# A change to a kernel

A Trainium2 kernel in raw Bass. Each change is traced through the code before it is run; then its result is given, and at the end why.

## The inputs

From the reference program:

~~~python
kernel_name = 'mk_audio_tower_d1_tok_audfeat256_r4_620835'
~~~

The reference program's inputs, by name, type and shape:

~~~text
x: float32 [128, 64, 750]
L0_tok_w: float32 [1, 64]
L0_tok_b: float32 [1]
L0_attn_Q: float32 [8, 32, 64]
L0_attn_K: float32 [8, 32, 64]
L0_attn_VO: float32 [8, 64, 64]
L0_ffn_hl_w: float32 [4, 16, 64]
L0_ffn_hl_b: float32 [4, 16]
L0_ffn_wq: float32 [4, 4, 16, 16]
L0_ffn_wk: float32 [4, 16, 16]
L0_ffn_wv: float32 [4, 16, 16]
L0_ffn_gate_w: float32 [4, 4, 64]
L0_ffn_gate_b: float32 [4, 4]
L0_ffn_ln_g: float32 [16]
L0_ffn_ln_b: float32 [16]
L0_ffn_fc1_w: float32 [16, 16]
L0_ffn_fc1_b: float32 [16]
L0_ffn_fc2_w: float32 [16, 16]
L0_ffn_fc2_b: float32 [16]
L0_ffn_fnorm_g: float32 [16]
L0_ffn_fnorm_b: float32 [16]
L0_ffn_fgate_w: float32 [4, 64]
~~~

## The kernel

This version passes the check below. Parts that the changes do not touch are left out, as marked.

~~~python
from contextlib import ExitStack
import concourse.bass as bass
from concourse import mybir
F32 = mybir.dt.float32
BF16 = mybir.dt.bfloat16
ALU = mybir.AluOpType
ACT = mybir.ActivationFunctionType
AX = mybir.AxisListType
NBATCH, NFEAT, NTIME = 128, 64, 750
KW = 8
NTOK = -(-NTIME // KW)
TP = 96
HEADS, RANK = 8, 32
NH, NE, HD = 4, 4, 16
# ... lines 15 to 21 stand in the diff
    return not isinstance(m, int) or 0 <= m < total
def bcast(ap, axis, n):
    ap = ap.unsqueeze(axis)
    shape = list(ap.shape)
    shape[axis] = n
    return ap.broadcast_to(shape)
def audio_tower(nc, x, tok_w, tok_b, attn_q, attn_k, attn_vo, hl_w, hl_b, wq, wk, wv, gate_w, gate_b,
                ln_g, ln_b, fc1_w, fc1_b, fc2_w, fc2_b, fnorm_g, fnorm_b, fgate_w, out):
    with ExitStack() as ctx:
        def sb(name, shape, dt=F32):
            return ctx.enter_context(nc.sbuf_tensor(name, shape, dt))
        def sem(name):
            return ctx.enter_context(nc.semaphore(name))
        psum = ctx.enter_context(nc.psum_tensor("psum", [128, 8, 512], F32))
        ident_w = sb("ident_w", [128, 128])
        ident = ident_w[:, :]
        neg_half = sb("neg_half", [128, 16])
        eps_c = sb("eps_c", [128, 16])
        tokb = sb("tokb", [128, 1])
        g_w = sb("g_w", [128, 2, 128])
        vo_w = sb("vo_w", [128, HEADS // 2, NFEAT])
# ... lines 43 to 48 stand in the diff
        pool_own = sem("pool_own")
        picked = sem("picked")
        consts_ready = sem("consts_ready")
        tok_loaded = sem("tok_loaded")
        attn_loaded = sem("attn_loaded")
        NPAIR = NBATCH // 2
        GP = 4
        NSLOT = 12
        GQ = GP // 2
        NCH = 6
        tw = sb("tw", [128, 62])
        pick = sb("pick", [128, 2, 32])
        tok_m = sb("tok_m", [128, 16])
        tok_mb = sb("tok_mb", [128, 16])
# ... lines 63 to 86 left out
        ln_bn = sb("ln_bn", [128, NJ, 6])
        ln_mv = sb("ln_mv", [128, NJ, 2])
        ln_ve = sb("ln_ve", [128, NJ])
        ln_rs = sb("ln_rs", [128, NJ])
        spot = sb("spot", [1, 1])
        xc = sb("xc", [128, NJ, NFEAT])
        xn = sb("xn", [128, 4, NJ, 2, NFEAT])
        xT = sb("xT", [128, 2, 4, TP])
        kp = sb("kp", [128, 2, 4, HP, TP])
        mx = sb("mx", [128, NT, 2, HP])
        pl = sb("pl", [128, NT, 2, HP])
        pr = sb("pr", [128, NT, 2, HP])
        pu = sb("pu", [128, NT, 2, HP, TP])
# ... lines 100 to 106 stand in the diff
        GC = NH * HD + NH + NH * NE
        gx = sb("gx", [128, NE, GC])
        gam = sb("gam", [128, 2, HD])
        bet = sb("bet", [128, 2, 2 * HD])
        fc1 = sb("fc1", [128, 128])
        fc2 = sb("fc2", [128, 96])
        wfg = sb("wfg", [128, NH, NFEAT])
        hm = sb("hm", [128, NJ, NH, NFEAT])
        causA = sb("causA", [128, 4, QB], BF16)
        causB = sb("causB", [128, NE, QB], BF16)
        l3_bn = sb("l3_bn", [128, NJ, 6])
        l3_mv = sb("l3_mv", [128, NJ, 2])
        l3_ve = sb("l3_ve", [128, NJ])
# ... lines 120 to 151 left out
        hxm = sb("hxm", [128, 256])
        ft = sb("ft", [128, NJ * NFEAT])
        fl = sb("fl", [128, NJ, NH])
        fe = sb("fe", [128, NJ, NH])
        fm = sb("fm", [128, NJ])
        fs = sb("fs", [128, NJ])
        fr = sb("fr", [128, NJ])
        ho = sb("ho", [128, 2, NJ * NFEAT])
        with ExitStack() as early:
            def first_use(name, shape):
                return early.enter_context(nc.sbuf_tensor(name, shape, F32))
            q_w = first_use("q_w", [RANK, HEADS, NFEAT])
            k_w = first_use("k_w", [RANK, HEADS, NFEAT])
# ... lines 165 to 172 stand in the diff
        ff_loaded = sem("ff_loaded")
        bias_in = sem("bias_in")
        tok_scored = sem("tok_scored")
        tok_shifted = sem("tok_shifted")
        tok_exped = sem("tok_exped")
        tok_normed = sem("tok_normed")
        tok_turned = sem("tok_turned")
        tok_ready = sem("tok_ready")
        g_made = sem("g_made")
        g_ready = sem("g_ready")
        w_split = sem("w_split")
        w_made = sem("w_made")
        w_read = sem("w_read")
        w_made2 = sem("w_made2")
        w_read2 = sem("w_read2")
        x_filled = sem("x_filled")
        x_scaled = sem("x_scaled")
# ... lines 190 to 285 left out
            return psum[:, bank:bank + NH, 0:NE * QB * (j + 1)].rearrange("p n (e u) -> p n e u", e=NE)
        def CT(bank):
            return psum[:, bank, :].rearrange("p (e c) -> p e c", e=NE)
        block = ctx.enter_context(nc.Block())
        @block.sync
        def _(sp):
            def load(n):
                for p in (2 * n, 2 * n + 1):
                    sp.dma_start(xs[:, p % NSLOT, 0:NTIME], x_pairs[p]).then_inc(x_loaded[p % NSLOT], 16)
            for n in range(4):
                load(n)
            sp.dma_start(q_w[:, :, :], attn_q.rearrange("h r d -> r h d")).then_inc(attn_loaded, 16)
            sp.dma_start(k_w[:, :, :], attn_k.rearrange("h r d -> r h d")).then_inc(attn_loaded, 16)
# ... lines 299 to 304 stand in the diff
                sp.dma_start(dst, src, allow_slow_non_contiguous=True).then_inc(ff_loaded, 16)
            sp.wait_ge(zeroed3, 6)
            for n in range(NH):
# ... lines 308 to 324 stand in the diff
            slow(gam[:, 0, :], ln_g.partition_broadcast(128))
            for i in range(2):
                slow(bet[:, 0, HD * i:HD * i + HD], ln_b.partition_broadcast(128))
            slow(gam[:, 1, :], fnorm_g.partition_broadcast(128))
            for i in range(2):
                slow(bet[:, 1, HD * i:HD * i + HD], fnorm_b.partition_broadcast(128))
            def move_v(p):
                sp.dma_start(vb[64:128, p, :, :, :], va[0:64, p, :, :, :]).then_inc(v_moved[p], 16)
                for n in range(1, NH):
                    sp.dma_start(vc[QB * n:QB * n + QB, p, :, :], va[0:QB, p, n, :, :]).then_inc(v_moved[p], 16)
            def store(g, p):
                quad = out[4 * g:4 * g + 4] if isinstance(g, int) else out[bass.ds(4 * g, 4)]
                for b in range(4 if g < NQUAD - 1 else 2):
                    sp.dma_start(quad[b, 0:2 * QB, :].rearrange("(j t) f -> t j f", j=2),
                                 ho[QB * b:QB * b + QB, p, 0:2 * NFEAT].rearrange("t (j f) -> t j f", j=2)).then_inc(out_done[p], 16)
                    sp.dma_start(quad[b, 2 * QB:NTOK, :],
                                 ho[QB * b:QB * b + NTOK - 2 * QB, p, 2 * NFEAT:3 * NFEAT]).then_inc(out_done[p], 16)
            def quad(q):
                for v in range(4):
                    g = 4 * q + v
                    if exists(g - 2, 26):
                        sp.wait_ge(x_filled, 3 * g - 3)
                        load(g - 2 + 6)
                    if exists(g - 4, NQUAD):
                        sp.wait_ge(f_vc, g - 3)
                        move_v(v % 2)
                    if exists(g - 10, NQUAD):
                        if exists(g - 10, TAIL):
                            sp.wait_ge(ho_made, 3 * g - 27)
                        if TAIL <= g - 10 < NQUAD:
                            sp.wait_ge(ho_made_late, 3 * g - 114)
                        store(g - 10, v % 2)
            for q in range(-1, 12):
                quad(q)
            for p in range(2):
# ... lines 360 to 377 stand in the diff
                pool.memset(pick[:, par, 16 * par:16 * par + 16], 1.0).then_inc(picked, 1)
            pool.wait_ge(picked, 2)
            for par in range(2):
                k = pick[:, par, 16 * par:16 * par + 16]
                pool.affine_select(out=k, in_=k, compare_op=ALU.is_ge, fill=0.0, base=0,
                                   pattern=[[-KW, 16]], channel_multiplier=1).then_inc(picked, 1)
            pool.wait_ge(picked, 4)
            for par in range(2):
                k = pick[:, par, 16 * par:16 * par + 16]
                pool.affine_select(out=k, in_=k, compare_op=ALU.is_ge, fill=0.0, base=KW - 1,
                                   pattern=[[KW, 16]], channel_multiplier=-1).then_inc(picked, 1)
            pool.memset(causA[:, :, :], 0.0).then_inc(causal_set, 1)
            pool.memset(causB[:, :, :], 0.0).then_inc(causal_set, 1)
# ... lines 391 to 398 left out
            def ln_power(g):
                pool.tensor_tensor(ln_ve[:, :], ln_mv[:, :, 1], eps_c[:, 12:12 + NJ], ALU.add).then_inc(ln_rstd, 1)
                pool.wait_ge(ln_rstd, 2 * g + 1)
                pool.tensor_tensor(ln_rs[:, :], ln_ve[:, :], neg_half[:, 0:NJ], ALU.pow).then_inc(ln_rstd, 1)
            def ln_apply(g, r):
                pool.tensor_tensor(xc[:, :, :], hj[:, g % HRING:g % HRING + 1, :].rearrange("p o (j f) -> p (o j) f", j=NJ), bcast(ln_mv[:, :, 0], 2, NFEAT),
                                   ALU.subtract).then_inc(ln_done, 1)
                pool.wait_ge(ln_done, 2 * g + 1)
                for a in range(2):
                    ins = pool.tensor_tensor(xn[:, r, :, a, :], xc[:, :, :], bcast(ln_rs[:, :], 2, NFEAT), ALU.mult)
                ins.then_inc(ln_done, 1)
            def norm_p(j):
                p = pu[:, j, :, :, 0:NTOK].rearrange("p a b u -> p (a b) u")
                pool.tensor_tensor(p, p, bcast(pr[:, j, :, :].rearrange("p a b -> p (a b)"), 2, NTOK),
                                   ALU.mult).then_inc(at_normed, 1)
            def power3(g):
                pool.tensor_tensor(l3_ve[:, :], l3_mv[:, :, 1], eps_c[:, 12:12 + NJ], ALU.add).then_inc(ln3_rstd, 1)
# ... lines 416 to 420 left out
            def gate_scale(p):
                pool.tensor_tensor(gn[:, :, :, :].rearrange("p j e (n x) -> p (j e) n x", n=NH),
                                   oc[:, p, :, :, 68:84].rearrange("p j e (n x) -> p (j e) n x", n=NH),
                                   bcast(r3[:, :, :, :].rearrange("p j e n -> p (j e) n"), 3, NE), ALU.mult).then_inc(g_scaled, 1)
            def gate_weight(g):
                pool.tensor_tensor(gw[:, :, :, :], ge[:, :, :, :].rearrange("p j n e -> p j e n"),
                                   bcast(gr[:, :, :], 2, NE), ALU.mult).then_inc(g_weight, 1)
# ... lines 428 to 430 left out
            def gate_mul(p):
                for j in range(NJ):
                    ins = pool.tensor_tensor(op[:, j, :, 0:NE].rearrange("p (n d) e -> p e n d", n=NH),
                                             oc[:, p, j, :, 0:64].rearrange("p e (n d) -> p e n d", n=NH),
                                             bcast(gw[:, j, :, :], 3, HD), ALU.mult)
                ins.then_inc(g_mul, 1)
            def norm_power(g, k, rstd):
                pool.tensor_tensor(st[:, k, 2, :], st[:, k, 1, :], eps_c[:, 0:NJ * NH], ALU.add).then_inc(rstd, 1)
                pool.wait_ge(rstd, 2 * g + 1)
                pool.tensor_tensor(st[:, k, 3, :], st[:, k, 2, :], neg_half[:, 0:NJ * NH], ALU.pow).then_inc(rstd, 1)
            def scale(k, mul):
                y = yc[:, k, :].rearrange("p (a d) -> p a d", d=HD)
                pool.tensor_tensor(y, y, bcast(st[:, k, 3, :], 2, HD), ALU.mult).then_inc(mul, 1)
            def norm_affine(g, k, done, order, dst):
                y = yc[:, k, :].rearrange("p (a d) -> p a d", d=HD)
                pool.tensor_tensor(y, y, bcast(gam[:, k, :], 1, NJ * NH), ALU.mult).then_inc(done, 1)
                pool.wait_ge(done, 2 * g + 1)
                y = yc[:, k, :].rearrange("p (" + order + " c) -> p " + order + " c", c=32, h=2)
                pool.tensor_tensor(dst, y,
                                   bcast(bcast(bet[:, k, :], 1, y.shape[2]), 1, y.shape[1]), ALU.add).then_inc(done, 1)
            def residual():
                z = ft[:, :].rearrange("p (h c) -> p h c", h=2)
                pool.tensor_tensor(z, z, fx[:, :, 0:96], ALU.add).then_inc(z_made, 1)
            def head_mul(p):
                pool.tensor_tensor(hm[:, :, :, :], bcast(fo[:, p, :].rearrange("p (j f) -> p j f", j=NJ), 2, NH), bcast(wfg[:, :, :], 1, NJ),
                                   ALU.mult).then_inc(hm_made, 1)
            def finish(g, p, half):
                pool.tensor_tensor(fe[:, :, :], fe[:, :, :], bcast(fr[:, :], 2, NH), ALU.mult).then_inc(ho_made, 1)
                pool.wait_ge(ho_made, 3 * g + 1)
                o = fo[:, p, :].rearrange("p (a d) -> p a d", d=HD)
                pool.tensor_tensor(o, o, bcast(fe[:, :, :].rearrange("p j n -> p (j n)"), 2, HD), ALU.mult).then_inc(ho_made, 1)
# ... lines 462 to 464 left out
                pool.tensor_tensor(ho[:, p, :], fo[:, p, :], hj[:, g % HRING, :], ALU.add).then_inc(ho_made, 1)
# ... lines 466 to 525 left out
        def _(pe):
            def turn(n, f, bank):
                for i in range(4):
                    pair, c = (f, i) if f < 2 else (i // 2, 4 + i % 2)
                    mm = pe.transpose(x_bank(bank)[:, 128 * i:128 * i + 128],
                                      xs[:, (2 * n + pair) % NSLOT, 128 * c:128 * c + 128], ident)
                mm.then_inc(x_filled, 1)
            def tok_score(n, bank):
                for h in range(GQ):
                    for p in (2 * h, 2 * h + 1):
                        slot = (2 * n + p) % NSLOT
                        pe.wait_ge(x_loaded[slot], 16 * ((2 * n + p) // NSLOT) + 16)
                        for c in range(4):
                            pe.matmul(tok_S(bank)[32 * c:32 * c + 32, :], tw[:, 30 - 2 * p:62 - 2 * p],
                                      xs[:, slot, 128 * c:128 * c + 128], start=(p == 0), stop=False)
                    i = 2 * GQ + h
                    for f in range(2):
                        slot = (2 * n + 2 * h + f) % NSLOT
                        for e in range(2):
                            k = 2 * f + e
                            mm = pe.matmul(tok_S(bank)[32 * k:32 * k + 32, :], tw[:, 30 - 2 * i:62 - 2 * i],
# ... lines 547 to 549 left out
                for par in range(2):
                    for b in range(4):
                        mm = pe.matmul(x_outj(bank)[32 * b:32 * b + 32, :].rearrange("p (j f) -> p j f", j=3), pick[:, par, :],
                                       xt[:, n % 2, b // 2, par::2, b % 2, :], start=(par == 0), stop=(par == 1))
                mm.then_inc(x_pooled, 1)
            def tok_turn(bank):
                pe.transpose(tok_P(bank), tok_e[:, :, :].rearrange("p w k -> p (w k)"), ident).then_inc(tok_turned, 1)
            def make_g(bank):
                pe.wait_ge(attn_loaded, 16 * 4)
                for half in range(2):
                    for i in range(2):
                        for par in range(2):
                            hd = 2 * (2 * i + half) + par
                            mm = pe.matmul(psum[64 * half:64 * half + 64, bank, 64 * (2 * i + par):64 * (2 * i + par) + 64],
# ... lines 564 to 570 stand in the diff
                        mm = pe.matmul(psum[0:HD, bank, c:c + HD], wk_s[:, n, :], wq_s[:, n, e, :], start=True, stop=True)
                mm.then_inc(w_made, 1)
# ... lines 573 to 589 stand in the diff
                    mm = pe.transpose(psum[:, bank, 128 * j:128 * j + 128], xn[:, r, j, :, :].rearrange("p a f -> p (a f)"), ident)
                mm.then_inc(at_turned, 1)
            def project(p, i, low, high):
                for half in range(2):
                    rows = slice(64 * half, 64 * half + 64)
                    mm = pe.matmul(psum[:, (low, high)[half], 0:4 * TP], g_w[rows, i, :], xT[rows, p, :, :].rearrange("p b t -> p (b t)"),
                                   start=True, stop=True)
                mm.then_inc(at_pa if i == 0 else at_pb, 1)
            def score(p, j, low, high):
                for b in range(4):
                    for par in range(2):
                        rows = slice(64 * par, 64 * par + 64)
                        mm = pe.matmul(psum[TB * b:TB * b + TB, (low, high)[par], 0:HP * NTOK],
# ... lines 603 to 619 left out
            def give_out(bank):
                for j in range(NT):
                    for half in range(2):
                        rows = slice(64 * half, 64 * half + 64)
                        mm = pe.matmul(psum[rows, bank, NFEAT * j:NFEAT * j + NFEAT], oT[rows, j, :, :].rearrange("p b t -> p (b t)"),
                                       ident[rows, 64 * half:64 * half + 64], start=True, stop=True)
                mm.then_inc(at_out, 1)
            def front_turn(bank):
                for j in range(NJ):
                    mm = pe.transpose(psum[:, bank, 128 * j:128 * j + 128], xn3[:, j, :, :].rearrange("p a f -> p (a f)"), ident)
# ... lines 630 to 633 left out
            def front_pair(k, low, high):
                front_k(0, wsx[:, :, :].rearrange("p n d -> p (n d)") if k == 0 else aq[:, 1, :, :].rearrange("p n d -> p (n d)"), low)
                front_k(1, aq[:, 0 if k == 0 else 2, :, :].rearrange("p n d -> p (n d)"), high).then_inc(f_ka if k == 0 else f_kb, 1)
            def front_last(low, high):
                front_k(0, aq[:, 3, :, :].rearrange("p n d -> p (n d)"), low)
                for b in range(4):
                    mm = pe.matmul(psum[0:TP, high, 64 * b:64 * b + 64], x3T[64:128, b, :],
                                   wtok[64:128, 0, :, :].rearrange("k n d -> k (n d)"), start=True, stop=True)
                mm.then_inc(f_kc, 1)
            def front_resid(bank):
                for b in range(4):
                    for j in range(NJ):
                        for n in range(NH):
                            c = NFEAT * j + HD * n
                            mm = pe.matmul(psum[QB * b:QB * b + QB, bank, c:c + HD], x3T[0:64, n, QB * j:QB * j + QB], wtok[0:64, 1, n, :],
# ... lines 649 to 664 left out
            def turn_p3(f, bank):
                j = ORDER[PT_J[f]]
                for e in range(NE):
                    if j == 2:
                        src, rows = pu3[2][:, e, f, :], TP
                    elif j == 1:
                        n, a = 2 * (f - 4) + e // 2, e % 2
                        src, rows = pu3[1][:, n, 2 * a:2 * a + 2, :].rearrange("p e u -> p (e u)"), 128
                    else:
                        src, rows = pu3[0][:, e, :, :].rearrange("p n u -> p (n u)"), 128
                    mm = pe.transpose(psum[0:rows, bank, 128 * e:128 * e + 128], src, ident)
# ... lines 676 to 701 left out
            def turn_rest(src, bank, done):
                for h in range(2):
                    mm = pe.transpose(psum[:, bank, 128 * h:128 * h + 128], src[:, h, :], ident)
# ... lines 705 to 711 left out
            def quad(q):
                for v in range(4):
# ... lines 714 to 724 left out
                    if exists(g - 4, NQUAD):
                        pe.wait_ge(c_guarded, 3 * g - 9)
                        if exists(g + 1, NQUAD):
                            pe.wait_ge(x_scaled, 3 * g + 5)
# ... lines 729 to 749 left out
                    if exists(g + 1, NQUAD):
# ... lines 751 to 756 left out
                        elif exists(g, NQUAD):
                            pe.wait_ge(x_scaled, 3 * g + 3)
# ... lines 759 to 768 left out
                    if exists(g - 3, NQUAD):
# ... lines 770 to 774 left out
                        else:
                            pe.wait_ge(x_scaled, 3 * g + 5)
# ... lines 777 to 795 left out
                    if exists(g + 1, NQUAD):
                        pe.wait_ge(x_scaled, 3 * g + 6)
# ... lines 798 to 876 left out
                    if exists(g + 2, NQUAD):
# ... lines 878 to 881 left out
                        elif exists(g + 1, NQUAD):
                            pe.wait_ge(x_scaled, 3 * g + 4)
# ... lines 884 to 896 left out
                    if exists(g - 1, NQUAD):
                        pe.wait_ge(at_oT, g)
                        give_out(4)
                    if exists(g - 2, NQUAD):
                        if exists(g, NQUAD):
                            pe.wait_ge(at_exped, 3 * g + 2)
                        else:
                            pe.wait_ge(t_made, g - 5)
                        if exists(g + 2, NQUAD):
                            pe.wait_ge(x_scaled, 3 * g + 7)
                        else:
                            pe.wait_ge(c_guarded, 3 * g - 8)
                        score3(v % 2, 0, 0)
# ... lines 910 to 915 stand in the diff
                        if exists(g - 1, NQUAD):
                            pe.wait_ge(at_added, g)
                        elif exists(g, NQUAD):
                            pe.wait_ge(at_xT, g + 1)
                        turn_x((v + 1) % 4, 4)
                    if exists(g - 3, NQUAD):
                        pe.wait_ge(c_guarded, 3 * g - 7)
                        turn_p3(5, 7)
                        if exists(g, NQUAD):
                            pe.wait_ge(at_exped, 3 * g + 3)
                        else:
                            pe.wait_ge(c_copied, 3 * g - 10)
                        turn_p3(4, 5)
# ... lines 929 to 956 left out
                            pe.wait_ge(p_copied, 7 * g - 17)
                        mix3((v + 1) % 2, 1, 4, 5)
                    if exists(g + 2, NQUAD):
                        if exists(g - 5, NQUAD):
                            pe.wait_ge(r1_fxc, g - 4)
                        elif exists(g - 3, NQUAD):
                            pe.wait_ge(p_copied, 7 * g - 15)
                        elif exists(g, NQUAD):
                            pe.wait_ge(at_exped, 3 * g + 1)
                        elif exists(g + 1, NQUAD):
                            pe.wait_ge(x_scaled, 3 * g + 5)
                        turn(g + 2, 0, 7)
            for q in range(-1, 12):
# ... lines 970 to 975 stand in the diff
                act.activation(tok_pT[:, n // GQ % 2, :], tok_P(bank), ACT.Copy).then_inc(tok_ready, 1)
            def store_h(n, bank):
                act.activation(hj[:, n % HRING, :], x_outj(bank), ACT.Copy).then_inc(h_pooled, 1)
            def copy_g(bank):
# ... lines 980 to 992 stand in the diff
            def copy_k(p, hp, bank):
                act.activation(kp[:, p, :, hp, :], psum[:, bank, 0:4 * TP].rearrange("p (b t) -> p b t", b=4),
                               ACT.Copy).then_inc(at_q, 1)
            def exp_s(j, low, high):
                for par in range(2):
                    for hp in range(HP):
                        ins = act.activation(pu[:, j, par, hp, 0:NTOK], psum[:, (low, high)[par], NTOK * hp:NTOK * hp + NTOK], ACT.Exp,
                                             bias=mx[:, j, par, hp:hp + 1], scale=-1.0, accum_out=pl[:, j, par, hp:hp + 1])
                ins.then_inc(at_exped, 1)
            def copy_cT(b, bank):
                act.activation(cT[:, :, :, b, :].rearrange("p h j t -> p j h t"),
                               psum[:, bank, 0:HP * TP].rearrange("p (j h t) -> p j h t", j=NT, h=HP), ACT.Copy).then_inc(
                    at_cT, 1)
            def copy_oT(bank):
                act.activation(oT[:, :, :, :].rearrange("p j b t -> p (j b t)"), psum[:, bank, 0:NT * 64], ACT.Copy).then_inc(at_oT, 1)
# ... lines 1008 to 1013 left out
            def front_xT(bank):
                act.activation(x3T[:, :, :].rearrange("p b (j t) -> p j b t", j=NJ),
                               psum[:, bank, 0:NJ * 128].rearrange("p (j b t) -> p j b t", j=NJ, b=4), ACT.Copy).then_inc(f_xT, 1)
            def front_sxT(p, bank):
                act.activation(sxT[:, p, :, :].rearrange("p j (b t) -> p j b t", b=4),
                               psum[:, bank, 0:NJ * 128].rearrange("p (b j t) -> p j b t", j=NJ, b=4), ACT.Copy).then_inc(f_sxT, 1)
            def front_kp(p, e, bank):
                act.activation(kp3[:, p, e, :, :].rearrange("p b t -> p (b t)"), psum[:, bank, 0:NJ * 128],
                               ACT.Copy).then_inc(f_kp, 1)
            def front_res(bank):
                act.activation(op[:, :, :, NE].rearrange("p j c -> p (j c)"), psum[:, bank, 0:NJ * NFEAT], ACT.Copy).then_inc(f_resid, 1)
            def front_vc(p, bank):
                act.activation(va[0:TP, p, :, :, 0:HD].rearrange("k n b d -> k b n d"),
                               psum[0:TP, bank, 0:256].rearrange("k (b n d) -> k b n d", b=4, n=NH), ACT.Copy).then_inc(f_vc, 1)
# ... lines 1028 to 1033 left out
            def copy_c(p, i, bank):
                act.activation(oc[:, p, ORDER[i], :, :].rearrange("p e c -> p (e c)"), psum[:, bank, 0:NE * GC],
                               ACT.Copy).then_inc(c_copied, 1)
            def copy_fxT(bank):
                act.activation(fxT[:, :], psum[:, bank, 0:256], ACT.Copy).then_inc(r1_fxc, 1)
# ... lines 1039 to 1178 left out
        def _(dve):
            def soft_tok(n, bank):
# ... lines 1181 to 1184 left out
                dve.tensor_scalar(tok_mb[:, :], tok_m[:, :], tokb[:, :], None, ALU.add).then_inc(tok_biased, 1)
                dve.wait_ge(tok_biased, G + 1)
                dve.scalar_tensor_tensor(out=tok_e[:, :, :], in0=s, scalar=tokb[:, :], in1=bcast(tok_mb[:, :], 2, KW),
                                         op0=ALU.add, op1=ALU.subtract).then_inc(tok_shifted, 1)
            def norm_tok(n):
                G = n // GQ
                dve.tensor_reduce(tok_l[:, :], tok_e[:, :, :], AX.X, ALU.add).then_inc(tok_summed, 1)
# ... lines 1192 to 1194 left out
                dve.tensor_tensor(tok_e[:, :, :], tok_e[:, :, :], bcast(tok_r[:, :], 2, KW), ALU.mult).then_inc(tok_normed, 1)
            def scale_x(n, f, bank):
                Q, pT_ = n % GQ, tok_pT[:, n // GQ % 2, :]
                i = 2 * Q + f if f < 2 else 2 * GQ + Q
                w = pT_.rearrange("p (k r) -> p k r", r=32)[:, :, 2 * i:2 * i + 2]
                if f < 2:
                    dve.tensor_tensor(xt[:, n % 2, f, 0:4, :, :], x_bank(bank).rearrange("p (k two f) -> p k two f", k=4, two=2),
                                      bcast(w, 3, NFEAT), ALU.mult).then_inc(x_scaled, 1)
                else:
                    w = pT_.rearrange("p (c e r) -> p c e r", c=2, r=32)[:, :, :, 2 * i:2 * i + 2]
                    for c in range(2):
                        ins = dve.tensor_tensor(xt[:, n % 2, c, 4:6, :, :],
                                                x_bank(bank)[:, 256 * c:256 * c + 256].rearrange("p (e two f) -> p e two f", e=2, two=2),
# ... lines 1208 to 1218 stand in the diff
            dve.memset(fc2[:, :], 0.0).then_inc(zeroed3, 1)
            dve.memset(aq[:, :, :, :], 0.0).then_inc(zeroed3, 1)
            dve.memset(wsx[:, :, :], 0.0).then_inc(zeroed3, 1)
            dve.memset(fx[:, :, 96:128], 0.0).then_inc(zeroed3, 1)
            dve.memset(va[:, :, :, :, HD:32], 1.0).then_inc(zeroed4, 1)
            dve.memset(xn3[:, :, :, 0:1], 1.0).then_inc(zeroed4, 1)
            dve.wait_ge(zeroed3, 6)
            dve.memset(wsx[0:1, :, HD:32], 1.0).then_inc(zeroed4, 1)
            dve.memset(wsx[NFEAT:NFEAT + 1, :, HD:32], 1.0).then_inc(zeroed4, 1)
            dve.memset(fx[:, :, 96:97], 1.0).then_inc(zeroed4, 1)
            dve.memset(fc1[96:97, 96:97], 1.0).then_inc(zeroed4, 1)
            dve.wait_ge(pool_own, 1)
# ... lines 1231 to 1237 stand in the diff
                                  -1.0 / HD, None, ALU.add).then_inc(gx_set, 1)
            dve.memset(pu[:, :, :, :, NTOK:TP], 0.0).then_inc(zeroed4, 1)
            dve.wait_ge(tok_loaded, 16 * 3)
            def ln_stats(g):
                for j in range(NJ):
                    ins = dve.bn_stats(ln_bn[:, j, :], hj[:, g % HRING:g % HRING + 1, NFEAT * j:NFEAT * j + NFEAT].rearrange("p o f -> p (o f)"))
                ins.then_inc(ln_stat, 1)
                dve.wait_ge(ln_stat, 2 * g + 1)
                dve.memset(spot[:, :], 0.0)
                for j in range(NJ):
                    ins = dve.bn_aggr(ln_mv[:, j, :], ln_bn[:, j, :])
                ins.then_inc(ln_stat, 1)
            def least(g, j, low, high):
# ... lines 1251 to 1259 left out
            def add_out(g, bank):
                r = hj[:, g % HRING:g % HRING + 1, :].rearrange("p o c -> p (o c)")
                dve.tensor_tensor(r, psum[:, bank, 0:NJ * NFEAT], r, ALU.add).then_inc(at_added, 1)
# ... lines 1263 to 1271 left out
            def soft(g, i, bank):
# ... lines 1273 to 1277 left out
                dve.tensor_tensor(p, S3(j, bank), bcast(mx3[:, i, :, :], 3, QB * (j + 1)),
                                  ALU.subtract).then_inc(shifted, 1)
            def guard(p, i, bank, high=None):
# ... lines 1281 to 1283 left out
                dve.scalar_tensor_tensor(out=ct3[:, i, :, :], in0=bcast(sxT[:, p, ORDER[i], :], 1, NE), scalar=0.0, in1=mixed,
# ... lines 1285 to 1288 left out
            def gate_shift(g):
                dve.tensor_reduce(gl[:, :, :], gn[:, :, :, :].rearrange("p j e c -> p j c e"), AX.X, ALU.add).then_inc(g_shifted, 1)
# ... lines 1291 to 1294 left out
                dve.tensor_tensor(l, l, bcast(gm[:, :], 2, NE), ALU.subtract).then_inc(g_shifted, 1)
            def gate_sum(g):
                dve.tensor_reduce(gs[:, :], ge[:, :, :, :].rearrange("p j n e -> p (j n) e"), AX.X, ALU.add).then_inc(g_inv, 1)
                dve.wait_ge(g_inv, 2 * g + 1)
                dve.reciprocal(gr[:, :, :].rearrange("p j n -> p (j n)"), gs[:, :]).then_inc(g_inv, 1)
            def centre(g):
                y = ft[:, :].rearrange("p (a d) -> p a d", d=HD)
                dve.tensor_reduce(st[:, 1, 0, :], y, AX.X, ALU.add).then_inc(z_cent, 1)
                dve.wait_ge(z_cent, 2 * g + 1)
                dve.scalar_tensor_tensor(out=yc[:, 1, :].rearrange("p (a d) -> p a d", d=HD), in0=bcast(st[:, 1, 0, :], 2, HD),
                                         scalar=-1.0 / HD, in1=y, op0=ALU.mult, op1=ALU.add).then_inc(z_cent, 1)
            def mix_experts(g):
                dve.tensor_reduce(yc[:, 0, :], op[:, :, :, :].rearrange("p j c e -> p (j c) e"), AX.X, ALU.add).then_inc(y_cent, 1)
            def variance(k, eps):
                dve.tensor_reduce(st[:, k, 1, :], ysq[:, k, :].rearrange("p (a d) -> p a d", d=HD), AX.X, ALU.add).then_inc(eps, 1)
            def norm_affine_late(g, k, done, order, dst):
                y = yc[:, k, :].rearrange("p (a d) -> p a d", d=HD)
                dve.tensor_tensor(y, y, bcast(gam[:, k, :], 1, NJ * NH), ALU.mult).then_inc(done, 1)
                dve.wait_ge(done, 2 * (g - TAIL) + 1)
                y = yc[:, k, :].rearrange("p (" + order + " c) -> p " + order + " c", c=32, h=2)
                dve.tensor_tensor(dst, y,
                                   bcast(bcast(bet[:, k, :], 1, y.shape[2]), 1, y.shape[1]), ALU.add).then_inc(done, 1)
            def residual_late():
                z = ft[:, :].rearrange("p (h c) -> p h c", h=2)
                dve.tensor_tensor(z, z, fx[:, :, 0:96], ALU.add).then_inc(z_made_late, 1)
            def head_mul_late(p):
                dve.tensor_tensor(hm[:, :, :, :], bcast(fo[:, p, :].rearrange("p (j f) -> p j f", j=NJ), 2, NH), bcast(wfg[:, :, :], 1, NJ),
                                   ALU.mult).then_inc(hm_made_late, 1)
            def finish_late(g, p, half):
                dve.tensor_tensor(fe[:, :, :], fe[:, :, :], bcast(fr[:, :], 2, NH), ALU.mult).then_inc(ho_made_late, 1)
                dve.wait_ge(ho_made_late, 3 * (g - TAIL) + 1)
                o = fo[:, p, :].rearrange("p (a d) -> p a d", d=HD)
                dve.tensor_tensor(o, o, bcast(fe[:, :, :].rearrange("p j n -> p (j n)"), 2, HD), ALU.mult).then_inc(ho_made_late, 1)
                dve.wait_ge(ho_made_late, 3 * (g - TAIL) + 2)
                dve.wait_ge(out_done[p], 8 * 16 * half)
                dve.tensor_tensor(ho[:, p, :], fo[:, p, :], hj[:, g % HRING, :], ALU.add).then_inc(ho_made_late, 1)
            def scale_late(k, mul):
                y = yc[:, k, :].rearrange("p (a d) -> p a d", d=HD)
                dve.tensor_tensor(y, y, bcast(st[:, k, 3, :], 2, HD), ALU.mult).then_inc(mul, 1)
# ... lines 1334 to 1340 left out
            def head_reduce():
                dve.tensor_reduce(fl[:, :, :], hm[:, :, :, :], AX.X, ALU.add).then_inc(fl_made, 1)
            def head_shift(g):
                dve.tensor_reduce(fm[:, :], fl[:, :, :], AX.X, ALU.max).then_inc(fl_shifted, 1)
                dve.wait_ge(fl_shifted, 2 * g + 1)
                dve.tensor_tensor(fl[:, :, :], fl[:, :, :], bcast(fm[:, :], 2, NH), ALU.subtract).then_inc(fl_shifted, 1)
            def head_sum(g):
                dve.tensor_reduce(fs[:, :], fe[:, :, :], AX.X, ALU.add).then_inc(fl_inv, 1)
                dve.wait_ge(fl_inv, 2 * g + 1)
                dve.reciprocal(fr[:, :], fs[:, :]).then_inc(fl_inv, 1)
            def quad(q):
                for v in range(4):
# ... lines 1353 to 1368 left out
                        dve.wait_ge(tok_scored, ((g + 2) // 2) + 1)
                        soft_tok(g + 2, 2)
                    if exists(g - 1, NQUAD):
                        dve.wait_ge(at_scored, 3 * g)
                        least(g - 1, 2, 5, 6)
                    if TAIL <= g - 6 < NQUAD:
                        dve.wait_ge(y_rstd, 2 * g - 10)
                        scale_late(0, y_mul_late)
                    if exists(g + 1, NQUAD):
                        dve.wait_ge(x_filled, 3 * g + 4)
                        dve.wait_ge(tok_ready, ((g + 1) // 2) + 1)
                        scale_x(g + 1, 2, 3)
                    if exists(g - 4, NQUAD):
# ... lines 1382 to 1388 stand in the diff
                    if exists(g - 1, NQUAD):
                        dve.wait_ge(at_exped, 3 * g - 1)
                        sums(g - 1, 1)
                    if exists(g - 2, NQUAD):
                        dve.wait_ge(at_added, g - 1)
                        stats3(g - 2)
                    if exists(g - 3, NQUAD):
                        dve.wait_ge(s_scored, 3 * g - 8)
                        soft(g - 3, 0, 0)
                    if TAIL <= g - 6 < NQUAD:
                        if TAIL <= g - 6 < NQUAD:
                            dve.wait_ge(y_mul_late, g - 34)
                        if TAIL <= g - 7 < NQUAD:
# ... lines 1402 to 1480 left out
                            dve.wait_ge(z_mul_late, g - 35)
                        if TAIL <= g - 9 < NQUAD:
                            dve.wait_ge(ho_made_late, 3 * g - 111)
                        norm_affine_late(g - 7, 1, fo_made_late, "h j", fo[:, (v + 1) % 2, :].rearrange("p (j h c) -> p h j c", j=NJ, h=2))
                    if exists(g - 3, NQUAD):
                        dve.wait_ge(p_mixed, 3 * g - 8)
                        guard((v + 1) % 2, 2, 3)
                    if exists(g, NQUAD):
                        dve.wait_ge(at_scored, 3 * g + 2)
                        least(g, 1, 0, 1)
                    if TAIL <= g - 6 < NQUAD:
                        dve.wait_ge(t_made, g - 5)
                        residual_late()
# ... lines 1494 to 1499 stand in the diff
                            dve.wait_ge(ho_made_late, 3 * g - 111)
                        head_sum(g - 8)
            for q in range(-1, 12):
                quad(q)
_INS = ["x", "L0_tok_w", "L0_tok_b", "L0_attn_Q", "L0_attn_K", "L0_attn_VO", "L0_ffn_hl_w", "L0_ffn_hl_b",
        "L0_ffn_wq", "L0_ffn_wk", "L0_ffn_wv", "L0_ffn_gate_w", "L0_ffn_gate_b", "L0_ffn_ln_g", "L0_ffn_ln_b",
        "L0_ffn_fc1_w", "L0_ffn_fc1_b", "L0_ffn_fc2_w", "L0_ffn_fc2_b", "L0_ffn_fnorm_g", "L0_ffn_fnorm_b",
        "L0_ffn_fgate_w"]
def kernel(**inputs):
    import numpy as np
    import concourse.bacc as bacc
    from concourse.bass_utils import run_bass_kernel_spmd
    nc = bacc.Bacc("TRN2", target_bir_lowering=False, num_devices=1)
# ... lines 1513 to 1521 left out
~~~

## The check

Each version is built for the chip and then run in the instruction-level simulator with its race detector on. The run must end, and the outputs must be finite and agree with the reference within bounds. A version can fail by a data race, a semaphore race, a deadlock, NaN or inf, wrong values, a read of memory that it has not written, or a refusal by the build. The simulator fills memory that was never written with NaN and refuses most reads of bytes that still belong to an earlier tile. The race detector takes semaphore waits and drains, with what follows from them, as order. Queue order serves between TensorE's matmuls and transposes, except in the row-tile case below; on another engine it does not order a compute instruction's write after an earlier compute instruction's read, whatever the distance. It also counts as data races, when nothing orders them, two engines on one PSUM bank and 32-partition quadrant, reads included; two matmuls from different row tiles of one tiling mode into one bank and quadrant; and two Pool instructions in which different Q7 cores both read or both write the same 16 partitions, the cores being counted from each operand's start partition. A wait on an engine's compute instruction covers its earlier compute instructions. Most reads of SBUF or PSUM bytes last written under another tensor's name are refused, padding included.

## Change 1, to the kernel above

~~~diff
--- before.py
+++ after.py
@@ -15,7 +15,8 @@
 QB = 32
 EPS_LN, EPS_FF = 1e-5, 1e-8
 MASKED = -1.0e30
-FF_LOADS = 16 * (6 * NH + 35)
+FF_LOADS = 16 * (5 * NH + 31)
+W_LOADS = 16 * (NH + 4)
 def positive(v):
     return not isinstance(v, int) or v > 0
 def exists(m, total):
@@ -43,6 +44,9 @@
         HRING = 10
         hj = sb("hj", [128, HRING, 3 * NFEAT])
         zeroed = sem("zeroed")
+        tw_zeroed = sem("tw_zeroed")
+        w_loaded = sem("w_loaded")
+        mw_set = sem("mw_set")
         zeroed2 = sem("zeroed2")
         zeroed3 = sem("zeroed3")
         zeroed4 = sem("zeroed4")
@@ -100,7 +104,6 @@
         pT = sb("pT", [128, NT, 2, HP, NT, TB])
         cT = sb("cT", [128, HP, NT, 4, TB])
         oT = sb("oT", [128, NT, 2, TB])
-        cen = sb("cen", [HD, HD])
         aq = sb("aq", [128, NE, NH, 32])
         wsx = sb("wsx", [128, NH, 32])
         wtok = sb("wtok", [128, 2, NH, HD])
@@ -165,8 +168,7 @@
             whl = first_use("whl", [HD, NH, NFEAT + 1])
             wq_s = first_use("wq_s", [HD, NH, NE, HD])
             wk_s = first_use("wk_s", [HD, NH, HD])
-            wvT = first_use("wvT", [HD, NH, HD])
-            m_s = first_use("m_s", [HD, NH, NE, HD])
+            mw = first_use("mw", [HD, NH, 112])
             whl2 = first_use("whl2", [HD, NH, 2, NFEAT])
         pu3 = [sb("pu3_0", [128, NE, NH, QB]), sb("pu3_1", [128, NH, NE, 2 * QB]), sb("pu3_2", [128, NE, NH, 3 * QB])]
         pT3 = [sb("pT3_0", [128, 1, NE, 4, QB]), sb("pT3_1", [128, 2, NE, 4, QB]), sb("pT3_2", [TP, NH, NE, 4, QB])]
@@ -299,6 +301,14 @@
             for par in range(2):
                 sp.dma_start(vo_w[64 * par:64 * par + 64, :, :],
                                attn_vo.rearrange("(hp par) d e -> par d hp e", par=2)[par]).then_inc(attn_loaded, 16)
+            def first(dst, src):
+                sp.dma_start(dst, src, allow_slow_non_contiguous=True).then_inc(w_loaded, 16)
+            first(whl[:, :, 0:NFEAT], hl_w.rearrange("n d h -> d n h"))
+            first(whl[:, :, NFEAT], hl_b.rearrange("n d -> d n"))
+            first(wq_s[:, :, :, :], wq.rearrange("n e o d -> o n e d"))
+            first(wk_s[:, :, :], wk.rearrange("n o d -> o n d"))
+            for n in range(NH):
+                first(mw[:, n, 64:80], wv[n].rearrange("o d -> d o"))
             for n in range(4, 6):
                 load(n)
             def slow(dst, src):
@@ -308,17 +318,12 @@
                 for e in range(NE):
                     slow(gx[32 * n:32 * n + HD, e, 68 + NE * n:68 + NE * n + NE],
                          gate_w[n, :, HD * e:HD * e + HD].rearrange("x d -> d x"))
-                slow(wvT[:, n, :], wv[n].rearrange("o d -> d o"))
             for k in range(2 * NJ):
                 rows = slice(HD * k, HD * k + HD)
                 slow(fc1[rows, rows], fc1_w.rearrange("o i -> i o"))
                 slow(fc2[rows, rows], fc2_w.rearrange("o i -> i o"))
                 slow(fc1[96:97, rows], fc1_b.rearrange("(o i) -> o i", o=1))
                 slow(fc2[96:97, rows], fc2_b.rearrange("(o i) -> o i", o=1))
-            slow(whl[:, :, 0:NFEAT], hl_w.rearrange("n d h -> d n h"))
-            slow(whl[:, :, NFEAT], hl_b.rearrange("n d -> d n"))
-            slow(wq_s[:, :, :, :], wq.rearrange("n e o d -> o n e d"))
-            slow(wk_s[:, :, :], wk.rearrange("n o d -> o n d"))
             for n in range(NH):
                 slow(gx[32 * n + HD:32 * n + HD + 1, 0, 68 + NE * n:68 + NE * n + NE], gate_b[n:n + 1, :])
             slow(wfg[:, :, :].rearrange("p n f -> p (n f)"), fgate_w.rearrange("n f -> (n f)").partition_broadcast(128))
@@ -360,18 +365,15 @@
                 sp.wait_ge(out_done[p], 8 * 16 * (NQUAD // 2))
         @block.gpsimd
         def _(pool):
+            pool.memset(tw[:, :], 0.0).then_inc(tw_zeroed, 1)
             pool.memset(ident_w[:, :], 0.0).then_inc(zeroed, 1)
             pool.memset(neg_half[:, :], -0.5).then_inc(zeroed, 1)
             pool.memset(minus[:, :], -1.0).then_inc(zeroed, 1)
             pool.memset(eps_c[:, 0:12], HD * EPS_FF).then_inc(zeroed, 1)
             pool.memset(eps_c[:, 12:16], EPS_LN).then_inc(zeroed, 1)
-            pool.memset(tw[:, :], 0.0).then_inc(zeroed, 1)
             pool.memset(pick[:, :, :], 0.0).then_inc(zeroed, 1)
             pool.memset(xs[:, :, NTIME:128 * NCH], 0.0).then_inc(zeroed, 1)
-            pool.wait_ge(zeroed, 8)
-            pool.dma_start(tw[0:NFEAT, 30:31], tok_w.rearrange("o f -> f o")).then_inc(tok_loaded, 16)
-            pool.dma_start(tw[NFEAT:128, 31:32], tok_w.rearrange("o f -> f o")).then_inc(tok_loaded, 16)
-            pool.dma_start(tokb[:, :], tok_b.partition_broadcast(128)).then_inc(tok_loaded, 16)
+            pool.wait_ge(zeroed, 7)
             pool.affine_select(out=ident, in_=ident, compare_op=ALU.not_equal, fill=1.0,
                                base=0, pattern=[[-1, 128]], channel_multiplier=1).then_inc(pool_own, 1)
             for par in range(2):
@@ -564,7 +566,7 @@
                                            k_w[:, hd, :], q_w[:, hd, :], start=True, stop=True)
                 mm.then_inc(g_made, 1)
             def make_w(bank):
-                pe.wait_ge(ff_loaded, FF_LOADS)
+                pe.wait_ge(w_loaded, W_LOADS)
                 for n in range(NH):
                     for e in range(NE):
                         c = HD * (NE * n + e)
@@ -573,17 +575,15 @@
             def make_w2(bank):
                 pe.wait_ge(causal_set, 10)
                 pe.wait_ge(gx_set, 2 * NE)
-                pe.wait_ge(bias_in, 1)
+                pe.wait_ge(mw_set, 2)
+                pe.wait_ge(ff_loaded, FF_LOADS)
                 for n in range(NH):
-                    w = whl2[:, n, :, :].rearrange("o a f -> o (a f)")
-                    pe.matmul(psum[:, bank, 64 * n:64 * n + 64], w, m_s[:, n, :, :].rearrange("p e d -> p (e d)"), start=True, stop=True)
-                    pe.matmul(psum[:, bank, 256 + HD * n:256 + HD * n + HD], w, wvT[:, n, :], start=True, stop=True)
-                    pe.matmul(psum[:, bank, 320 + HD * n:320 + HD * n + HD], w, cen[:, :], start=True, stop=True)
-                    mm = pe.matmul(psum[:, bank, 384 + HD * n:384 + HD * n + HD], w, ident[0:HD, 0:HD], start=True, stop=True)
+                    mm = pe.matmul(psum[:, bank, 112 * n:112 * n + 112], whl2[:, n, :, :].rearrange("o a f -> o (a f)"), mw[:, n, :],
+                                   start=True, stop=True)
                 mm.then_inc(w_made2, 1)
             pe.wait_ge(pool_own, 1)
             pe.wait_ge(picked, 6)
-            pe.wait_ge(zeroed, 8)
+            pe.wait_ge(zeroed, 7)
             pe.wait_ge(tok_loaded, 16 * 3)
             def turn_x(r, bank):
                 for j in range(NJ):
@@ -910,6 +910,7 @@
                     if g - 1 == 0:
                         if exists(g - 1, NQUAD):
                             pe.wait_ge(w_split, 1)
+                            pe.wait_ge(x_scaled, 3 * g + 7)
                         make_w(3)
                     if exists(g + 1, NQUAD):
                         pe.wait_ge(ln_done, 2 * g + 4)
@@ -970,6 +971,10 @@
                 quad(q)
         @block.scalar
         def _(act):
+            act.dma_start(tokb[:, :], tok_b.partition_broadcast(128)).then_inc(tok_loaded, 16)
+            act.wait_ge(tw_zeroed, 1)
+            act.dma_start(tw[0:NFEAT, 30:31], tok_w.rearrange("o f -> f o")).then_inc(tok_loaded, 16)
+            act.dma_start(tw[NFEAT:128, 31:32], tok_w.rearrange("o f -> f o")).then_inc(tok_loaded, 16)
             def exp_tok():
                 act.activation(tok_e[:, :, :], tok_e[:, :, :], ACT.Exp).then_inc(tok_exped, 1)
             def copy_tok(n, bank):
@@ -980,13 +985,15 @@
                 act.activation(g_w[:, :, :].rearrange("p i c -> p (i c)"), psum[:, bank, 0:256], ACT.Copy,
                                scale=-float(NFEAT) ** -0.5).then_inc(g_ready, 1)
             def copy_m(bank):
-                act.activation(m_s[:, :, :, :].rearrange("p n e d -> p (n e d)"), psum[0:HD, bank, 0:256], ACT.Copy,
+                act.activation(mw[:, :, 0:64], psum[0:HD, bank, 0:256].rearrange("p (n c) -> p n c", n=NH), ACT.Copy,
                                scale=float(HD) ** 0.5).then_inc(w_read, 1)
             def copy_w(bank):
+                made = psum[:, bank, 0:448].rearrange("p (n c) -> p n c", n=NH)
                 act.activation(aq[:, :, :, 0:HD].rearrange("p e n d -> p n e d"),
-                               psum[:, bank, 0:256].rearrange("p (n e d) -> p n e d", n=NH, e=NE), ACT.Copy).then_inc(w_read2, 1)
-                act.activation(wtok[:, :, :, :].rearrange("p a n d -> p (a n d)"), psum[:, bank, 256:384], ACT.Copy).then_inc(w_read2, 1)
-                act.activation(wsx[:, :, 0:HD], psum[:, bank, 384:448].rearrange("p (n d) -> p n d", n=NH), ACT.Copy).then_inc(w_read2, 1)
+                               made[:, :, 0:64].rearrange("p n (e d) -> p n e d", e=NE), ACT.Copy).then_inc(w_read2, 1)
+                act.activation(wtok[:, :, :, :].rearrange("p a n d -> p n a d"),
+                               made[:, :, 64:96].rearrange("p n (a d) -> p n a d", a=2), ACT.Copy).then_inc(w_read2, 1)
+                act.activation(wsx[:, :, 0:HD], made[:, :, 96:112], ACT.Copy).then_inc(w_read2, 1)
             def copy_xT(p, bank):
                 act.activation(xT[:, p, :, :].rearrange("p b (j t) -> p j b t", j=NJ),
                                psum[:, bank, 0:4 * TP].rearrange("p (j b t) -> p j b t", j=NJ, b=4), ACT.Copy).then_inc(at_xT, 1)
@@ -1208,11 +1215,13 @@
                                                 bcast(w[:, c, :, :], 3, NFEAT), ALU.mult)
                     ins.then_inc(x_scaled, 1)
             def split_w():
-                dve.wait_ge(ff_loaded, FF_LOADS)
+                dve.wait_ge(w_loaded, W_LOADS)
                 for a in range(2):
                     dve.tensor_copy(whl2[:, :, a, 0], whl[:, :, NFEAT])
                     ins = dve.tensor_tensor(whl2[:, :, a, 1:NFEAT], whl[:, :, 1:NFEAT], bcast(whl[:, :, 0], 2, NFEAT - 1), ALU.subtract)
                 ins.then_inc(w_split, 1)
+            def scale_gam():
+                dve.wait_ge(ff_loaded, FF_LOADS)
                 dve.tensor_scalar(gam[:, :, :], gam[:, :, :], float(HD) ** 0.5, None, ALU.mult).then_inc(bias_in, 1)
             dve.memset(gx[:, :, :], 0.0).then_inc(zeroed3, 1)
             dve.memset(fc1[:, :], 0.0).then_inc(zeroed3, 1)
@@ -1231,7 +1240,8 @@
             heads = ident.rearrange("p (n c) -> p n c", n=NH)
             for e in range(NE):
                 dve.tensor_copy(gx[:, e, 64:68], heads[:, :, HD]).then_inc(gx_set, 1)
-            dve.tensor_scalar(cen[:, :], ident[0:HD, 0:HD], -1.0 / HD, None, ALU.add).then_inc(bias_in, 1)
+            dve.tensor_scalar(mw[:, :, 80:96], bcast(ident[0:HD, 0:HD], 1, NH), -1.0 / HD, None, ALU.add).then_inc(mw_set, 1)
+            dve.tensor_copy(mw[:, :, 96:112], bcast(ident[0:HD, 0:HD], 1, NH)).then_inc(mw_set, 1)
             for n in range(NH):
                 rows = slice(32 * n, 32 * n + HD)
                 dve.tensor_scalar(gx[rows, :, HD * n:HD * n + HD], bcast(ident[rows, 32 * n:32 * n + HD], 1, NE),
@@ -1382,7 +1392,7 @@
                         dve.wait_ge(p_mixed, 3 * g - 10)
                         guard(v % 2, 0, 7)
                     if g - 2 == 0:
-                        split_w()
+                        scale_gam()
                     if exists(g - 2, NQUAD):
                         dve.wait_ge(at_out, g - 1)
                         add_out(g - 2, 4)
@@ -1494,6 +1504,8 @@
                     if exists(g + 1, NQUAD):
                         dve.wait_ge(h_pooled, g + 2)
                         ln_stats(g + 1)
+                    if g + 1 == 0:
+                        split_w()
                     if exists(g - 8, NQUAD):
                         dve.wait_ge(fl_exped, g - 7)
                         if TAIL <= g - 9 < NQUAD:
~~~

### Trace

**1. Hunks in order.**
- Constants: FF_LOADS becomes 16*(5*NH+31), and W_LOADS is 16*(NH+4).
- Semaphores `tw_zeroed`, `w_loaded` and `mw_set` are new.
- `cen`, `wvT` and `m_s` go. `mw` [16, 4, 112] comes, among the early buffers.
- SP: eight `first` loads (whl twice, wq_s, wk_s, mw 64:80 four times) are issued before load(4). The eight slow ones go.
- Pool: the tw memset is first and signals `tw_zeroed`. The `zeroed` wait drops to 7. The three token DMAs leave.
- PE: `make_w` waits `w_loaded`. `make_w2` waits `mw_set` and `ff_loaded`, and issues one 112-column matmul per n. The start waits `zeroed` 7. An x_scaled wait guards bank 3.
- ACT: issues the token DMAs. `copy_m` and `copy_w` get new layouts.
- DVE: `split_w` is split in two, with `scale_gam` at g=2 and `split_w` at g=-1. Two mw constants replace cen.

**2. Do the load counts match?** Old ff loads: gx 16, wvT 4, fc1/fc2 6*4=24, whl/wq/wk 4, gate_b 4, wfg 1, gam/bet 6, giving 59 = 6*4+35. Removing 8 leaves 51 = 5*4+31. New `first` loads: 4 + 4 = 8 = NH+4, so W_LOADS is 128. Each wait asks for the full total on its semaphore, and the Trainium skill's DMA page states that only the full count means the data has landed. Both counts agree.

**3. Early memory.** Per partition in floats: q_w 512, k_w 512, whl 260, wq_s 256, wk_s 64, mw 448, whl2 512, together 2564 (before, 2436). The pu3 tensors that follow take 512+1024+1536 = 3072, so the early range still lies under pu3. The first printed pu3 work is `soft(g - 3, 0, 0)` at g=3, behind `s_scored`. Those scores come from aq, which `copy_w` makes after `w_made2`, hence after mw and whl2 are read. The overlay order follows that chain, although the call site of `make_w2` is left out.

**4. Token loads on ACT.** tokb needs no zeroing. The tw writes come after `act.wait_ge(tw_zeroed, 1)`, which the Pool memset signals on completion. PE and DVE wait for `tok_loaded` 48 = three DMAs. PE also reads the memset columns of tw. Its `tok_loaded` wait follows the DMAs, which follow `tw_zeroed`, so those are ordered too. The DMAs are plain fp32 copies from ACT, a legal issuer. The source "o f -> f o" has last dimension 1, and the same call without a flag stood on Pool. The Trainium skill does not say whether a builder check of the last dimension differs per engine.

**5. Does the smaller `zeroed` count hold?** Signals now: ident_w, neg_half, minus, eps_c twice, pick, xs = 7. Pool and PE wait 7. DVE used to get the Pool memsets through `tok_loaded` as well. It still has `dve.wait_ge(pool_own, 1)`, whose affine_select comes after Pool's wait for 7. A `zeroed` 8 wait in an omitted line would hang, but none is printed.

**6. mw, who writes what.** Columns 0:64 come from `copy_m` on ACT. Columns 64:80 are the wv loads, covered on PE by `w_loaded` in `make_w`, earlier in the same queue. Columns 80:96 and 96:112 are DVE, covered by `mw_set` 2. That totals 112 with no gap or overlap. `bcast(ident[0:HD, 0:HD], 1, NH)` is [16,4,16] against [16,4,16]. ident is ordered by the `pool_own` wait above these lines. The PE wait for `w_read` before `make_w2` sits in omitted lines that the change leaves alone, and `copy_m` still increments it once.

**7. The merged matmul.** lhsT is whl2 [16,128], rhs is [16,112], and the output is [128,112] at 112*n. The last ends at 448, inside 512 columns. Each has start and stop set, so clearing the bank's bits for the next n loses no sum: none accumulates.

**8. Do the copies pick the right columns?** `make_w` writes column HD*(NE*n+e), so "p (n c)" with c=64 gives n, then (e d), which matches mw 0:64. In `copy_w`, 0:64 goes to aq as n e d. Columns 64:80 (wv) and 80:96 (centring) go to wtok a=0 and a=1, the old order 256:320 and 320:384. Columns 96:112 (identity) go to wsx. There are still three increments of `w_read2`. Every operand has at most three free dimensions, and fp32 is used throughout.

**9. Bank 3 at g=1.** Formerly `w_split` came from DVE at g=2, after `scale_x(g + 1, 2, 3)` had read bank 3. With `split_w` at g=-1 that release is lost. The added wait is x_scaled >= 3*1+7 = 10. DVE scales three pieces per quad. `scale_x(3, 2, 3)` at g=2 waits x_filled 3*2+4 = 10, the first fill of quad 3, so f=2 goes first in its quad and is scale number 3*3+1 = 10. The wait therefore covers exactly the bank 3 read. Between it and the old `split_w` stood only the `guard` block, absent at g=2. The other holders of bank 3 keep the same ordering as before.

**10. Could that wait hang?** DVE had to get past the same `scale_x` to reach the old `split_w`, so nothing further is asked of it. At g=-1 `split_w` needs only `w_loaded`, whose DMAs SP issues with no wait in front. `w_split` reaches 1 once. PE waits for it at g=1 before whl2 is read in `make_w2`.

**11. split_w data.** Column 0 is a copy of whl[..., 64] and columns 1:64 are the difference, for both a. The last instruction's signal covers the earlier ones. No read of whl2 happens inside the function.

**12. Who lost the ff_loaded order?** PE now gets it in `make_w2`, before the made weights lead to use of gx, fc1 and fc2. DVE gets it in `scale_gam` at g=2, the old place. Pool reads gam and wfg far later, through DVE results such as y_cent that come after g=2. SP issues these loads after `zeroed3` 6, with no dependence on make_w2, so no cycle arises.

**13. bias_in.** It formerly reached 2 (cen and gam) and now reaches 1. The printed waiter, `pe.wait_ge(bias_in, 1)`, was for cen and is gone, replaced by `mw_set`. A wait for 2 in the omitted lines would hang. None is printed, and step 12 shows Pool has another order for gam.

**14. Weighing.** No fault follows from the printed lines. The riskiest new access is `make_w(3)` writing bank 3 now that `split_w` runs early, and `pe.wait_ge(x_scaled, 3 * g + 7)` closes it at 10. What remains is an unseen waiter on `bias_in` or `zeroed` that needs the old total. The forecast is that this version will pass.

Verdict before the run: it passes the check (chance of passing: 85 in 100).

### Result

The version passed the check. It also gave the right result on a Trainium2 chip.

## Why change 1 passed

A near version failed with a data race:

~~~text
PsumBankConflict: PSUM bank conflict (core 0): DVE READ(psum) and the earlier PE WRITE(psum) both use PSUM bank 3, partitions 0-31, and nothing orders them: the earlier instruction is PE instruction #252 and engine DVE is only synchronized with PE instructions through #240.
Prior Instruction I-2922 :  PE Matmult out=[dt.float32@psum_set+1616:[[4096, 16], [1, 16]]] in=[dt.float32@wq_s_set+80:[[256, 16], [1, 16]], dt.float32@wk_s_set+16:[[64, 16], [1, 16]]] start_tensor_calc=True stop_tensor_calc=True tile_size=(32, 32) tile_position=(0, 0) 
[cut]
~~~

From that version to this one:

~~~diff
--- before.py
+++ after.py
@@ -911,4 +911,5 @@
                         if exists(g - 1, NQUAD):
                             pe.wait_ge(w_split, 1)
+                            pe.wait_ge(x_scaled, 3 * g + 7)
                         make_w(3)
                     if exists(g + 1, NQUAD):
~~~

The risky place is PSUM bank 3 at g = 1, where `make_w(3)` writes a bank that DVE may not have finished reading, or may not have read yet: in the message the PE write comes first.

The old kernel was protected by `pe.wait_ge(w_split, 1)` alone. `split_w()` ran on DVE at g = 2, after `scale_x(g + 1, 2, 3)`, so its signal also covered that read of bank 3. This change calls `split_w()` under `if g + 1 == 0:`, at g = -1, so `w_split` no longer says anything about the read.

The added `pe.wait_ge(x_scaled, 3 * g + 7)` asks for 10. `scale_x(3, 2, 3)` waits for `x_filled` 3*2+4 = 10 and, as the first piece of quad 3, raises `x_scaled` from 9 to 10. The wait therefore covers it.

The near version lacks only this line. Its message names a DVE READ against PE instruction #252 in bank 3. Offset 1616 is 3*512 + 80, the `make_w` output for n = 1, e = 1. The printed part of the message identifies the DVE side only as a read of `psum`; `scale_x(3, 2, 3)` fits it, since its `x_scaled` signal is what the added line waits for.

The deciding rule is in the message and in the Trainium skill's PSUM page: two engines on one bank and 32-partition quadrant must be ordered. That page also says such an overlap on the chip raises an error and can spoil data. The near version on a chip: not run.

The trace in hindsight. The forecast was right. Step 9 decided it: it saw that the early `split_w` gives up the release of bank 3 and counted the new wait as 3*1+7 = 10, against nine scalings for quads 0 to 2 plus one. Step 10 showed that this wait cannot hang.

Step 9's order of the fills within a quad rests partly on left-out lines, as does step 6's `w_read` wait before `make_w2`. The pass settles the doubts in steps 5, 13 and 14 over unseen waits for the old totals of `zeroed` and `bias_in`, and step 4's doubt over the builder accepting the token loads on ACT.

To carry over. When a signalling block is moved earlier on its engine, list the reads that stood before it and that its semaphore also released, and check that each consumer, above all a writer of a shared PSUM bank, has another wait whose count covers them.
